# A change to a kernel

A Trainium2 kernel in raw Bass. Each change is traced through the code before it is run; then its result is given, and at the end why.

## The inputs

From the reference program:

~~~python
kernel_name = 'mk_flamingo_gated_d1_seqx_r8_21f7b5'
~~~

The reference program's inputs, by name, type and shape:

~~~text
x: float32 [64, 64, 256]
ctx_2048: float32 [64, 64, 256]
g_xattn: float32 [1]
g_ffn: float32 [1]
L0_xattn_Wq: float32 [256, 256]
L0_xattn_Wk: float32 [256, 256]
L0_xattn_Wv: float32 [256, 256]
L0_ffn_w_gate: float32 [1024, 256]
L0_ffn_w_up: float32 [1024, 256]
L0_ffn_w_down: float32 [256, 1024]
~~~

## The kernel

This version passes the check below.

~~~python
import concourse.bass as bass
from concourse import mybir
from contextlib import ExitStack
F32 = mybir.dt.float32
F32R = mybir.dt.float32r
F16 = mybir.dt.float16
BF16 = mybir.dt.bfloat16
I32 = mybir.dt.int32
ALU = mybir.AluOpType
ACT = mybir.ActivationFunctionType
AX = mybir.AxisListType
BATCH, SEQ, DIM = 64, 64, 256
HEADS, HD = 32, 8
HIDDEN = 1024
P = 128
PAIRS = BATCH * SEQ // P
GROUP = 4
GROUPS = PAIRS // GROUP
KD = DIM // P
CH = HIDDEN // P
GRP_T = 8
ROUNDS = 2
TPR = GRP_T // ROUNDS
VW = 2 * HD
KROW = 4 * HD
LN_EPS, RMS_EPS = 1e-5, 1e-6
RSQRT_BITS = float(0x5F3759DF - (1 << 22))
NEWTON = 3
SCALE = float(HD) ** -0.5
FFN_PIECES = [
    [("D", 0, 0), ("D", 0, 1), ("D", 1, 0), ("D", 1, 1), ("D", 2, 0), ("D", 2, 1)],
    [("D", 3, 0), ("D", 3, 1), ("G", 0), ("U", 0), ("G", 1), ("U", 1)],
    [("G", 2), ("U", 2), ("G", 3), ("U", 3), ("G", 4), ("U", 4)],
    [("G", 5), ("U", 5), ("G", 6), ("U", 6), ("G", 7), ("U", 7)],
]
FIRST_PIECES = [[], [(kind, c) for c in range(3) for kind in "GU"], [(kind, c) for c in range(3, 6) for kind in "GU"],
                [(kind, c) for c in range(6, CH) for kind in "GU"]]
class Step:
    def __init__(self, turn, half, q):
        self.turn, self.half, self.q = turn, half, q
        self.grp = turn * 2 + half
    def back(self, n):
        place = GROUP * self.half + self.q - n
        turns, place = divmod(place, 2 * GROUP)
        return Step(self.turn + turns, place // GROUP, place % GROUP)
    def exists(self):
        return 0 <= GROUP * self.grp + self.q < PAIRS
    def done(self, back=0, per=1):
        return self.grp * (GROUP * per) + per * (self.q - back + 1)
    def part(self, n, per):
        return self.grp * (GROUP * per) + (per * self.q + n)
    def group_count(self, per_group, back, extra=0):
        return self.grp * per_group + (extra - per_group * back)
    def pair(self):
        return GROUP * self.grp + self.q
    def ring(self, n):
        return (GROUP * self.half + self.q) % n
    def pieces(self):
        if self.grp == 1:
            return FIRST_PIECES[self.q] + [None] * (6 - len(FIRST_PIECES[self.q]))
        out = []
        for piece in FFN_PIECES[self.q]:
            back = 2 if piece[0] == "D" else 1
            ok = 0 <= self.grp - back < GROUPS
            out.append(piece if ok else None)
        return out
def slots(emit):
    for i in range(PAIRS + 2 * GROUP):
        group, q = divmod(i, GROUP)
        emit(Step(group // 2, group % 2, q))
def run(work, pair, *more):
    if pair.exists():
        work(pair, *more)
FIRST = Step(0, 0, 0)
def is_first(s):
    return (s.grp, s.q) == (0, 0)
FILL_PAIRS = 7
AHEAD = 2
def filling(s):
    return 0 <= GROUP * s.grp + s.q < FILL_PAIRS
def feeding(s):
    return GROUP * s.grp + s.q >= GROUP + 3
def wait(eng, sem, value):
    if not isinstance(value, int) or value > 0:
        eng.wait_ge(sem, value)
def flamingo_block(nc, x, ctx_in, g_attn, g_ffn, w_qkv, w_up, w_down, out):
    x_t = x.rearrange("(i t b) s d -> i t (b s) d", b=P // SEQ, t=2 * GROUP)
    c_t = ctx_in.rearrange("(i t b) s d -> i t (b s) d", b=P // SEQ, t=2 * GROUP)
    out_g = out.rearrange("(i g t b) s d -> i g (b s) t d", b=P // SEQ, t=GROUP, g=2)
    wqkv_d = w_qkv.rearrange("(k p) n -> p k n", p=P)
    wup_d = w_up.rearrange("(k p) n -> p k n", p=P)
    wdn_d = w_down.rearrange("(k p) n -> p k n", p=P)
    stack = ExitStack()
    with stack:
        def sb(name, shape, dt=F32):
            return stack.enter_context(nc.sbuf_tensor(name, shape, dt))
        def sem(name):
            return stack.enter_context(nc.semaphore(name))
        wqkv_hi, wqkv_lo = (sb(f"wqkv_{n}", [P, KD, 3 * DIM], F32R) for n in ("hi", "lo"))
        wup_hi, wup_lo = (sb(f"wup_{n}", [P, KD, 2 * HIDDEN], F32R) for n in ("hi", "lo"))
        wdn_hi, wdn_lo = (sb(f"wdn_{n}", [P, CH, DIM], F32R) for n in ("hi", "lo"))
        stage = sb("stage", [P, 2, 1024])
        ident32 = sb("ident32", [P, P])
        ident16 = sb("ident16", [P, P], F16)
        neg_half = sb("neg_half", [P, 1])
        one_and_half = sb("one_and_half", [P, 1])
        eps = sb("eps", [P, 1])
        gates = sb("gates", [P, 2])
        tgates = sb("tgates", [P, 2])
        ffn_gate = sb("ffn_gate", [P, 1])
        xbuf = sb("xbuf", [P, 8, DIM])
        cbuf = sb("cbuf", [P, 4, DIM])
        st1, mv1, ve1, rstd1 = sb("st1", [P, 6]), sb("mv1", [P, 2]), sb("ve1", [P, 1]), sb("rstd1", [P, 1])
        st2, mv2, ve2, rstd2 = sb("st2", [P, 6]), sb("mv2", [P, 2]), sb("ve2", [P, 1]), sb("rstd2", [P, 1])
        spare = sb("spare", [P, 2])
        xn = sb("xn", [P, 2, DIM])
        tT_hi, tT_lo = (sb(f"tT_{n}", [P, 2 * KD, P], F32R) for n in ("hi", "lo"))
        sq = sb("sq", [P, 2 * DIM])
        ss, half_ms, rqk, nt = (sb(n, [P, 2 * HEADS]) for n in ("ss", "half_ms", "rqk", "nt"))
        qk32 = sb("qk32", [P, 2 * DIM])
        q4 = sb("q4", [P, HEADS, 4, HD], F16)
        kz_flat = sb("kz", [P, GRP_T * 2 * 2 * 2 * KROW], F16)
        kz = kz_flat[:, :].rearrange("p (g a u z c d) -> p g a u z c d", a=2, u=2, z=2, c=4, d=HD)
        qT = sb("qT", [P, GRP_T, 2, SEQ], F16)
        kT = sb("kT", [P, 2, GRP_T, 2, SEQ], F16)
        vz_flat = sb("vz", [P, 2 * HEADS // 2 * 2 * 2 * VW])
        vz = vz_flat[:, :].rearrange("p (u t b a c) -> p u t b a c", u=2, b=2, a=2, c=VW)
        p32 = sb("p32", [P, ROUNDS, 2, 512])
        oT = sb("oT", [P, 512])
        asum = sb("asum", [P, DIM])
        rinv = sb("rinv", [P, HEADS])
        xr = sb("xr", [P, 8, DIM])
        yn = sb("yn", [P, 2, DIM])
        yT_hi, yT_lo = (sb(f"yT_{n}", [P, 2, KD, 512], F32R) for n in ("hi", "lo"))
        hb = sb("hb", [P, 3, 512])
        h_hi, h_lo = (sb(f"h_{n}", [P, CH, 512], F32R) for n in ("hi", "lo"))
        obuf = sb("obuf", [P, GROUP, DIM])
        bank = [stack.enter_context(nc.psum_tensor(f"bank{i}", [P, 512], F32)) for i in range(8)]
        ffn_ps = bank[0:3]
        tr_ps, qk_ps, o_ps = bank[3:6]
        s_ps = bank[6:8]
        def qk_bank(s):
            return ffn_ps[2] if filling(s) and s.q % 2 else qk_ps
        def v_ps(s):
            return (ffn_ps[0] if filling(s) else tr_ps)[:, 0:DIM]
        y_ps = s_ps[1][:, 0:DIM]
        def kz_rows(low, a):
            return kz[:, :, a, :, a, 2 * low:2 * low + 2, :]
        def k32(a):
            k = qk32[:, DIM:2 * DIM].rearrange("p (g u a d) -> p g u a d", u=2, a=2, d=HD)
            return k[:, :, :, a, :].unsqueeze(3).broadcast_to([P, GRP_T, 2, 2, HD])
        def ffn_bank(piece):
            kind, n = piece[0], piece[1]
            return ffn_ps[(n if kind == "D" else GROUP + 2 * n + (kind == "U")) % 3]
        names = """x_in0 x_in1 x_in2 x_in3 c_in0 c_in1 c_in2 c_in3 w_in0 w_in1 gate_in out_stored
            zeroed kz_zeroed ident_made const_made w_hi w_lo tanh_g gate_half
            bn1 mv1_done ve1_done rstd1_done xn_done tr_done tT_hi_done tT_lo_done qk_done v_done
            sq_done ss_done half_ms_done seeded newton nt1 nt2 nt3 norm_done hi_q hi_k lo_q lo_k qT_done kT_done
            v_taken s_done p_done pv_done oT_done o_done rinv_done attn_done x1_done bn2 mv2_done ve2_done rstd2_done yn_done
            y_tr yT_hi_done yT_lo_done up_done tanh_done gt_done h_done h_hi_done h_lo_done
            down_done out_ready""".split()
        S = {n: sem(n) for n in names}
        x_in = [S[f"x_in{i}"] for i in range(4)]
        c_in = [S[f"c_in{i}"] for i in range(4)]
        w_in = [S[f"w_in{i}"] for i in range(2)]
        pieces = [(wqkv_d[:, k, :], wqkv_hi[:, k, :], wqkv_lo[:, k, :]) for k in range(KD)]
        for k in range(KD):
            for u in range(2):
                c = slice(u * HIDDEN, (u + 1) * HIDDEN)
                pieces.append((wup_d[:, k, c], wup_hi[:, k, c], wup_lo[:, k, c]))
        for u in range(2):
            c = slice(4 * u, 4 * u + 4)
            flat = "p k n -> p (k n)"
            pieces.append((wdn_d[:, c, :], wdn_hi[:, c, :].rearrange(flat), wdn_lo[:, c, :].rearrange(flat)))
        QKV_PIECES, UP_PIECES = KD, 3 * KD
        def staged(i):
            return stage[:, i % 2, 0:pieces[i][1].shape[1]]
        def split_in_slot(s):
            i = QKV_PIECES + s.pair()
            return [i] if i < len(pieces) else []
        block = stack.enter_context(nc.Block())
        @block.sync
        def _(sp):
            def load_weights(i):
                if i >= 2:
                    sp.wait_ge(S["w_lo"], i - 1)
                dst = staged(i)
                if i >= UP_PIECES:
                    dst = dst.rearrange("p (k n) -> p k n", n=DIM)
                sp.dma_start(dst, pieces[i][0]).then_inc(w_in[i % 2], 16)
            def load_pair(s):
                pair = GROUP * s.half + s.q
                wait(sp, S["x1_done"], s.done(8))
                wait(sp, S["tr_done"], s.done(4))
                sp.dma_start(xbuf[:, s.ring(8), :], x_t[s.turn, pair, :, :]).then_inc(x_in[s.q], 16)
                sp.dma_start(cbuf[:, s.q, :], c_t[s.turn, pair, :, :]).then_inc(c_in[s.q], 16)
            def flip_q(s):
                wait(sp, S["s_done"], s.done(1, ROUNDS))
                sp.wait_ge(S["lo_q"], s.done())
                sp.dma_start(qT[:, :, :, :].rearrange("p g b n -> p g (b n)"), q4[:, :, :, :].rearrange("p h c d -> p (h c d)"),
                             transpose=True).then_inc(S["qT_done"], 16)
            def flip_k(s):
                sp.wait_ge(S["lo_k"], s.done())
                for b in range(2):
                    rows = slice(SEQ * b, SEQ * (b + 1))
                    sp.dma_start(kT[:, b, :, :, :].rearrange("p g a m -> p (g a) m"), kz_flat[rows, :],
                                 transpose=True).then_inc(S["kT_done"], 16)
            def emit(s):
                if s.pair() + AHEAD >= GROUP:
                    run(load_pair, s.back(-AHEAD))
                if QKV_PIECES <= s.pair() < len(pieces) - 2:
                    load_weights(s.pair() + 2)
                run(flip_q, s.back(2))
                run(flip_k, s.back(2))
            load_pair(Step(0, 0, 0))
            load_weights(0)
            load_weights(1)
            for q in range(1, GROUP):
                load_pair(Step(0, 0, q))
            for col, g in enumerate((g_attn, g_ffn)):
                sp.dma_start(gates[:, col:col + 1], g.partition_broadcast(P)).then_inc(S["gate_in"], 16)
            load_weights(2)
            load_weights(3)
            for i in range(PAIRS + 2):
                group, q = divmod(i, GROUP)
                emit(Step(group // 2, group % 2, q))
        @block.tensor
        def _(pe):
            mm = nc.tensor.matmul
            def product(o, left, right, first, last):
                (lh, ll), (rh, rl) = left, right
                mm(o, lh, rh, start=first, stop=False)
                mm(o, lh, rl, start=False, stop=False)
                return mm(o, ll, rh, start=False, stop=last)
            def transposes(s):
                pe.wait_ge(c_in[s.q], s.group_count(16, -1))
                if not filling(s.back(1)):
                    wait(pe, S["v_taken"], s.done(1))
                pe.wait_ge(S["xn_done"], s.done())
                for k in range(KD):
                    nc.tensor.transpose(tr_ps[:, k * P:(k + 1) * P], xn[:, s.ring(2), k * P:(k + 1) * P],
                                        ident32[:, :])
                for k in range(KD):
                    last = nc.tensor.transpose(tr_ps[:, (KD + k) * P:(KD + k + 1) * P],
                                               cbuf[:, s.q, k * P:(k + 1) * P], ident32[:, :])
                last.then_inc(S["tr_done"], 1)
            def project(s, part):
                if is_first(s):
                    pe.wait_ge(S["w_lo"], QKV_PIECES)
                pe.wait_ge(S["tT_hi_done"], s.done())
                pe.wait_ge(S["tT_lo_done"], s.done())
                def one(o, source, col):
                    for k in range(KD):
                        last = product(o, (tT_hi[:, KD * source + k, :], tT_lo[:, KD * source + k, :]),
                                       (wqkv_hi[:, k, col:col + DIM], wqkv_lo[:, k, col:col + DIM]),
                                       k == 0, k == KD - 1)
                    return last
                if part == "qk":
                    wait(pe, S["norm_done"], s.done(2 if filling(s) else 1))
                    one(qk_bank(s)[:, 0:DIM], 0, 0)
                    one(qk_bank(s)[:, DIM:2 * DIM], 1, DIM).then_inc(S["qk_done"], 1)
                else:
                    wait(pe, S["v_taken"], s.done(1))
                    one(v_ps(s), 1, 2 * DIM).then_inc(S["v_done"], 1)
            def scores(s, r):
                if r == 0:
                    pe.wait_ge(S["qT_done"], s.done(0, 16))
                    pe.wait_ge(S["kT_done"], s.done(0, 32))
                    wait(pe, S["p_done"], s.done(1, 2 * ROUNDS))
                    wait(pe, S["yT_lo_done"], s.done(2))
                else:
                    pe.wait_ge(S["p_done"], s.part(2, 2 * ROUNDS))
                for tt in range(TPR):
                    g = TPR * r + tt
                    for b in range(2):
                        for u in range(2):
                            rows = slice(SEQ * u, SEQ * (u + 1))
                            o = s_ps[u][:, :].rearrange("p (t b n) -> p t b n", t=TPR, b=2)
                            last = mm(o[:, tt, b, :], kT[rows, b, g, :, :].rearrange("p a m -> p (a m)"), qT[rows, g, b, :], start=True, stop=True)
                last.then_inc(S["s_done"], 1)
            def attend(s, r):
                if r == 0:
                    pe.wait_ge(S["v_taken"], s.done())
                    wait(pe, S["attn_done"], s.done(1))
                pe.wait_ge(S["p_done"], s.part(2 * r + 2, 2 * ROUNDS))
                for k in range(TPR // 2):
                    for b in range(2):
                        for j in range(4):
                            tt, u = 2 * k + j // 2, j % 2
                            t = 2 * (TPR * r + tt) + u
                            col = (TPR // 2 * r + k) * P + b * SEQ
                            last = mm(o_ps[32 * j:32 * j + 32, col:col + SEQ],
                                      vz[:, s.ring(2), t, b, :, :].rearrange("p a c -> p (a c)"),
                                      p32[:, r, u, tt * P + b * SEQ:tt * P + (b + 1) * SEQ], start=True, stop=True)
                last.then_inc(S["pv_done"], 1)
            def out_transposes(s):
                pe.wait_ge(S["oT_done"], s.done())
                for k in range(4):
                    cols = slice(k * P, (k + 1) * P)
                    last = nc.tensor.transpose(o_ps[:, cols], oT[:, cols], ident32[:, :])
                last.then_inc(S["o_done"], 1)
            def y_transposes(s):
                pe.wait_ge(S["yn_done"], s.done())
                pe.wait_ge(S["p_done"], s.done(-1, 2 * ROUNDS) if s.back(-1).exists() else 2 * ROUNDS * PAIRS)
                for k in range(KD):
                    last = nc.tensor.transpose(y_ps[:, k * P:(k + 1) * P], yn[:, s.ring(2), k * P:(k + 1) * P],
                                               ident32[:, :])
                last.then_inc(S["y_tr"], 1)
            def ffn_piece(s, i):
                piece = s.pieces()[i]
                if piece is None:
                    return
                if piece[0] == "D":
                    _, j, part = piece
                    if (j, part) == (0, 0):
                        pe.wait_ge(S["gt_done"], s.group_count(CH, 1))
                        if s.grp == 2:
                            pe.wait_ge(S["w_lo"], len(pieces))
                    if j >= 3 and part == 0:
                        pe.wait_ge(S["out_ready"], s.group_count(GROUP, 2, j - 2))
                    o = ffn_bank(piece)[:, 0:DIM]
                    tok = slice(j * P, (j + 1) * P)
                    for c in range(CH // 2 * part, CH // 2 * (part + 1)):
                        if j == 0:
                            pe.wait_ge(S["h_lo_done"], s.group_count(CH, 2, c + 1))
                        last = product(o, (h_hi[:, c, tok], h_lo[:, c, tok]), (wdn_hi[:, c, :], wdn_lo[:, c, :]),
                                       c == 0, c == CH - 1)
                    if part:
                        last.then_inc(S["down_done"], 1)
                    return
                up, c = piece[0] == "U", piece[1]
                if c == 0 and not up:
                    pe.wait_ge(S["yT_hi_done"], s.group_count(GROUP, 0))
                    pe.wait_ge(S["yT_lo_done"], s.group_count(GROUP, 0))
                    if s.grp == 1:
                        pe.wait_ge(S["w_lo"], UP_PIECES)
                n = 2 * c + up
                if s.grp == 1 and n == 1:
                    pe.wait_ge(S["norm_done"], FILL_PAIRS // 2 * 2)
                if s.grp == 1 and n == 2:
                    pe.wait_ge(S["v_taken"], FILL_PAIRS)
                if n < 3:
                    wait(pe, S["out_ready"], s.group_count(GROUP, 2, n + 2) if s.grp > 1 else 0)
                elif up:
                    pe.wait_ge(S["gt_done"], s.group_count(CH, 1, c))
                else:
                    pe.wait_ge(S["h_done"], s.group_count(CH, 1, c - 1))
                col = slice(up * HIDDEN + c * P, up * HIDDEN + (c + 1) * P)
                half = 1 - s.half
                for k in range(KD):
                    last = product(ffn_bank(piece)[:, :], (wup_hi[:, k, col], wup_lo[:, k, col]),
                                   (yT_hi[:, half, k, :], yT_lo[:, half, k, :]), k == 0, k == KD - 1)
                last.then_inc(S["up_done"], 1)
            pe.wait_ge(S["ident_made"], 2)
            def emit_filling(s):
                run(transposes, s)
                run(attend, s.back(3), 1)
                run(y_transposes, s.back(4))
                run(project, s, "qk")
                run(out_transposes, s.back(3))
                run(scores, s.back(2), 0)
                run(project, s, "v")
                run(scores, s.back(2), 1)
                run(attend, s.back(2), 0)
            def emit(s):
                if filling(s):
                    emit_filling(s)
                    return
                if not filling(s.back(1)):
                    run(project, s.back(1), "qk")
                run(attend, s.back(3), 1)
                run(y_transposes, s.back(4))
                if not filling(s.back(1)):
                    run(project, s.back(1), "v")
                ffn_piece(s.back(2), 0)
                run(out_transposes, s.back(3))
                run(transposes, s)
                run(scores, s.back(2), 0)
                ffn_piece(s.back(2), 1)
                ffn_piece(s.back(2), 2)
                run(scores, s.back(2), 1)
                run(attend, s.back(2), 0)
                ffn_piece(s.back(2), 3)
                ffn_piece(s.back(2), 4)
                ffn_piece(s.back(2), 5)
            slots(emit)
        @block.scalar
        def _(act):
            def split_weights(i):
                act.wait_ge(w_in[i % 2], 16 * (i // 2 + 1))
                nc.scalar.activation(pieces[i][1], staged(i), ACT.Copy).then_inc(S["w_hi"], 1)
            def split_more(s):
                for i in split_in_slot(s):
                    split_weights(i)
            def exps(s, r):
                act.wait_ge(S["s_done"], s.part(r + 1, ROUNDS))
                for u in range(2):
                    nc.scalar.activation(p32[:, r, u, :], s_ps[u][:, :], ACT.Exp, scale=SCALE).then_inc(S["p_done"], 1)
            def t_hi(s):
                act.wait_ge(S["tr_done"], s.done())
                nc.scalar.activation(tT_hi[:, :, :].rearrange("p k n -> p (k n)"), tr_ps[:, :],
                                     ACT.Copy).then_inc(S["tT_hi_done"], 1)
            def take_v(s):
                act.wait_ge(S["v_done"], s.done())
                wait(act, S["pv_done"], s.done(2, ROUNDS))
                for b in range(2):
                    heads = v_ps(s)[SEQ * b:SEQ * (b + 1), :].rearrange("p (t a d) -> p t a d", a=2, d=HD)
                    for a in range(2):
                        last = nc.scalar.activation(vz[SEQ * a:SEQ * (a + 1), s.ring(2), :, b, a, 0:HD], heads[:, :, a, :],
                                                    ACT.Copy)
                last.then_inc(S["v_taken"], 1)
            def squares(s):
                act.wait_ge(S["qk_done"], s.done())
                nc.scalar.activation(sq[:, :], qk_bank(s)[:, :], ACT.Square, scale=float(HD) ** -0.5).then_inc(S["sq_done"], 1)
            def y_hi(s):
                act.wait_ge(S["y_tr"], s.done())
                nc.scalar.activation(yT_hi[:, s.half, :, s.q * P:(s.q + 1) * P],
                                     y_ps.rearrange("p (k n) -> p k n", k=KD),
                                     ACT.Copy).then_inc(S["yT_hi_done"], 1)
            def k_high(s):
                act.wait_ge(S["norm_done"], s.done())
                wait(act, S["kT_done"], s.done(1, 32))
                for a in range(2):
                    last = nc.scalar.activation(kz_rows(0, a), k32(a), ACT.Copy)
                last.then_inc(S["hi_k"], 1)
            def take_oT(s):
                act.wait_ge(S["pv_done"], s.done(0, ROUNDS))
                nc.scalar.activation(oT[:, :], o_ps[:, :], ACT.Copy).then_inc(S["oT_done"], 1)
            def ffn_event(s, i):
                piece = s.pieces()[i]
                if piece is None or piece[0] == "D":
                    return
                c = piece[1]
                if piece[0] == "G":
                    act.wait_ge(S["up_done"], s.group_count(2 * CH, 1, 2 * c + 1))
                    wait(act, S["h_lo_done"], s.group_count(CH, 1, max(c - 2, 0)))
                    nc.scalar.activation(hb[:, c % 3, :], ffn_bank(piece)[:, :], ACT.Tanh,
                                         scale=0.5).then_inc(S["tanh_done"], 1)
                else:
                    act.wait_ge(S["h_done"], s.group_count(CH, 1, c + 1))
                    nc.scalar.activation(h_hi[:, c, :], hb[:, c % 3, :], ACT.Copy).then_inc(S["h_hi_done"], 1)
            def store_out(s):
                if s.grp >= 2:
                    if s.q == 1:
                        last = s.grp - 2 == GROUPS - 1
                        for j in range(GROUP) if last else (None,):
                            rows = slice(0, GROUP) if j is None else slice(j, j + 1)
                            act.wait_ge(S["out_ready"], s.group_count(GROUP, 2, rows.stop))
                            act.dma_start(out_g[s.turn - 1, s.half, :, rows, :],
                                          obuf[:, rows, :]).then_inc(S["out_stored"], 16)
                    elif s.q == 2:
                        act.wait_ge(S["out_stored"], s.group_count(16, 1))
            for i in range(QKV_PIECES):
                split_weights(i)
            def squash_gates():
                act.wait_ge(S["gate_in"], 32)
                nc.scalar.activation(tgates[:, :], gates[:, :], ACT.Tanh).then_inc(S["tanh_g"], 1)
            def emit_filling(s):
                if not is_first(s):
                    run(t_hi, s)
                run(take_oT, s.back(3))
                run(y_hi, s.back(4))
                run(take_v, s.back(1))
                run(squares, s)
                run(k_high, s.back(1))
                run(exps, s.back(2), 0)
                split_more(s)
                run(exps, s.back(2), 1)
            def emit(s):
                if filling(s):
                    emit_filling(s)
                    return
                if not filling(s.back(1)):
                    run(squares, s.back(1))
                run(take_oT, s.back(3))
                run(y_hi, s.back(4))
                run(take_v, s.back(1))
                ffn_event(s.back(2), 0)
                run(t_hi, s)
                run(exps, s.back(2), 0)
                ffn_event(s.back(2), 1)
                run(k_high, s.back(1))
                ffn_event(s.back(2), 2)
                store_out(s.back(2))
                run(exps, s.back(2), 1)
                ffn_event(s.back(2), 4)
                ffn_event(s.back(2), 3)
                ffn_event(s.back(2), 5)
            run(t_hi, FIRST)
            squash_gates()
            act.wait_ge(S["zeroed"], 2)
            act.wait_ge(S["kz_zeroed"], 1)
            slots(emit)
            act.wait_ge(S["out_stored"], 16 * (GROUPS - 1 + GROUP))
        @block.vector
        def _(dve):
            v = nc.vector
            v.memset(one_and_half[:, :], 1.5)
            v.memset(neg_half[:, :], -0.5).then_inc(S["const_made"], 1)
            v.memset(vz_flat[:, :], 0.0).then_inc(S["zeroed"], 1)
            def split_weights(i):
                dve.wait_ge(S["w_hi"], i + 1)
                v.tensor_tensor(pieces[i][2], staged(i), pieces[i][1].bitcast(F32), ALU.subtract).then_inc(S["w_lo"], 1)
            def split_more(s):
                for i in split_in_slot(s):
                    split_weights(i)
            def first_stats(s):
                dve.wait_ge(x_in[s.q], s.group_count(16, -1))
                v.bn_stats(st1[:, :], xbuf[:, s.ring(8), :]).then_inc(S["bn1"], 1)
            def first_mean(s):
                dve.wait_ge(S["bn1"], s.done())
                v.memset(spare[:, 0:1], 0.0)
                v.bn_aggr(mv1[:, :], st1[:, :]).then_inc(S["mv1_done"], 1)
            def first_norm(s):
                dve.wait_ge(S["rstd1_done"], s.done())
                v.tensor_scalar(xn[:, s.ring(2), :], xbuf[:, s.ring(8), :], mv1[:, 0:1], rstd1[:, 0:1],
                                ALU.subtract, ALU.mult).then_inc(S["xn_done"], 1)
            def t_lo(s):
                dve.wait_ge(S["tT_hi_done"], s.done())
                flat = "p k n -> p (k n)"
                v.tensor_tensor(tT_lo[:, :, :].rearrange(flat), tr_ps[:, :],
                                tT_hi[:, :, :].rearrange(flat).bitcast(F32), ALU.subtract).then_inc(S["tT_lo_done"], 1)
            def sums_of_squares(s):
                dve.wait_ge(S["sq_done"], s.done())
                v.tensor_reduce(ss[:, :], sq[:, :].rearrange("p (h d) -> p h d", d=HD), AX.X, ALU.add).then_inc(S["ss_done"], 1)
            def half_means(s):
                dve.wait_ge(S["ss_done"], s.done())
                v.tensor_scalar(half_ms[:, :], ss[:, :], RMS_EPS, 0.5, ALU.add, ALU.mult).then_inc(S["half_ms_done"], 1)
            def guess(s):
                dve.wait_ge(S["half_ms_done"], s.done())
                v.tensor_scalar(rqk[:, :].bitcast(I32), half_ms[:, :].bitcast(I32), -0.5, RSQRT_BITS,
                                ALU.mult, ALU.add).then_inc(S["seeded"], 1)
            def qk_norm(s):
                dve.wait_ge(S["newton"], s.done(0, NEWTON))
                wait(dve, S["lo_k"], s.done(1))
                v.tensor_tensor(qk32[:, :].rearrange("p (h d) -> p h d", d=HD),
                                qk_bank(s)[:, :].rearrange("p (h d) -> p h d", d=HD),
                                rqk[:, :].unsqueeze(2).broadcast_to([P, 2 * HEADS, HD]), ALU.mult).then_inc(S["norm_done"], 1)
            q32 = qk32[:, 0:DIM].rearrange("p (h d) -> p h d", d=HD).unsqueeze(2).broadcast_to([P, HEADS, 2, HD])
            def q_high(s):
                dve.wait_ge(S["norm_done"], s.done())
                wait(dve, S["qT_done"], s.done(1, 16))
                v.tensor_copy(q4[:, :, 0:4:2, :], q32).then_inc(S["hi_q"], 1)
            def q_low(s):
                dve.wait_ge(S["hi_q"], s.done())
                v.tensor_tensor(q4[:, :, 1:4:2, :], q32, q4[:, :, 0:4:2, :], ALU.subtract).then_inc(S["lo_q"], 1)
            def inverses(s):
                dve.wait_ge(S["o_done"], s.done())
                v.reciprocal(rinv[:, :], o_ps[:, :].rearrange("p (h c) -> p h c", c=VW)[:, :, HD]).then_inc(S["rinv_done"], 1)
            def normalize(s):
                dve.wait_ge(S["rinv_done"], s.done())
                v.tensor_tensor(asum[:, :].rearrange("p (h d) -> p h d", d=HD),
                                o_ps[:, :].rearrange("p (h c) -> p h c", c=VW)[:, :, 0:HD],
                                rinv[:, :].unsqueeze(2).broadcast_to([P, HEADS, HD]), ALU.mult).then_inc(S["attn_done"], 1)
            def residual(s):
                dve.wait_ge(S["attn_done"], s.done())
                v.scalar_tensor_tensor(out=xr[:, s.ring(8), :], in0=asum[:, :], scalar=tgates[:, 0:1], in1=xbuf[:, s.ring(8), :],
                                       op0=ALU.mult, op1=ALU.add).then_inc(S["x1_done"], 1)
            def second_stats(s):
                dve.wait_ge(S["x1_done"], s.done())
                v.bn_stats(st2[:, :], xr[:, s.ring(8), :]).then_inc(S["bn2"], 1)
            def second_mean(s):
                dve.wait_ge(S["bn2"], s.done())
                v.memset(spare[:, 1:2], 0.0)
                v.bn_aggr(mv2[:, :], st2[:, :]).then_inc(S["mv2_done"], 1)
            def second_norm(s):
                dve.wait_ge(S["rstd2_done"], s.done())
                v.tensor_scalar(yn[:, s.ring(2), :], xr[:, s.ring(8), :], mv2[:, 0:1], rstd2[:, 0:1],
                                ALU.subtract, ALU.mult).then_inc(S["yn_done"], 1)
            def y_lo(s):
                dve.wait_ge(S["yT_hi_done"], s.done())
                cols = slice(s.q * P, (s.q + 1) * P)
                v.tensor_tensor(yT_lo[:, s.half, :, cols], y_ps.rearrange("p (k n) -> p k n", k=KD),
                                yT_hi[:, s.half, :, cols].bitcast(F32), ALU.subtract).then_inc(S["yT_lo_done"], 1)
            def ffn_event(s, i):
                piece = s.pieces()[i]
                if piece is None:
                    return
                if piece[0] == "D":
                    _, j, part = piece
                    if part:
                        dve.wait_ge(S["down_done"], s.group_count(GROUP, 2, j + 1))
                        pair = GROUP * s.half + j
                        v.scalar_tensor_tensor(out=obuf[:, j, :], in0=ffn_bank(piece)[:, 0:DIM], scalar=ffn_gate[:, 0:1],
                                               in1=xr[:, pair, :], op0=ALU.mult, op1=ALU.add).then_inc(S["out_ready"], 1)
                    return
                c = piece[1]
                buf = hb[:, c % 3, :]
                if piece[0] == "G":
                    dve.wait_ge(S["tanh_done"], s.group_count(CH, 1, c + 1))
                    v.scalar_tensor_tensor(out=buf, in0=buf, scalar=1.0, in1=ffn_bank(piece)[:, :],
                                           op0=ALU.add, op1=ALU.mult).then_inc(S["gt_done"], 1)
                else:
                    dve.wait_ge(S["up_done"], s.group_count(2 * CH, 1, 2 * c + 2))
                    dve.wait_ge(S["gt_done"], s.group_count(CH, 1, c + 1))
                    v.tensor_tensor(buf, buf, ffn_bank(piece)[:, :], ALU.mult).then_inc(S["h_done"], 1)
            def ones_and_zeros():
                dve.wait_ge(S["zeroed"], 1)
                for a in range(2):
                    last = v.memset(vz[SEQ * a:SEQ * (a + 1), :, :, :, a, HD], 1.0)
                last.then_inc(S["zeroed"], 1)
                v.memset(kz_flat[:, :], 0.0).then_inc(S["kz_zeroed"], 1)
            def halve_gate():
                dve.wait_ge(S["tanh_g"], 1)
                v.tensor_scalar(ffn_gate[:, :], tgates[:, 1:2], 0.5, None, ALU.mult).then_inc(S["gate_half"], 1)
                dve.wait_ge(S["gate_half"], 1)
            def emit_filling(s):
                run(first_stats, s.back(-1))
                run(first_mean, s.back(-1))
                run(second_norm, s.back(4))
                if not is_first(s):
                    run(t_lo, s)
                run(y_lo, s.back(4))
                run(first_norm, s.back(-1))
                run(qk_norm, s.back(1))
                run(q_high, s.back(1))
                run(q_low, s.back(1))
                run(inverses, s.back(3))
                run(normalize, s.back(3))
                run(sums_of_squares, s)
                run(half_means, s)
                run(guess, s)
                run(residual, s.back(3))
                run(second_stats, s.back(3))
                run(second_mean, s.back(3))
                split_more(s)
            def emit(s):
                if filling(s):
                    emit_filling(s)
                    return
                if filling(s.back(1)):
                    run(second_norm, s.back(4))
                else:
                    run(first_stats, s)
                    run(first_mean, s)
                    run(sums_of_squares, s.back(1))
                    run(half_means, s.back(1))
                    run(guess, s.back(1))
                    run(first_norm, s)
                run(y_lo, s.back(4))
                ffn_event(s.back(2), 0)
                run(inverses, s.back(3))
                run(normalize, s.back(3))
                run(residual, s.back(3))
                run(t_lo, s)
                ffn_event(s.back(2), 1)
                if not feeding(s):
                    run(second_stats, s.back(3))
                    run(second_mean, s.back(3))
                run(qk_norm, s.back(1))
                run(q_high, s.back(1))
                run(q_low, s.back(1))
                if feeding(s):
                    run(second_stats, s.back(3))
                    run(second_mean, s.back(3))
                ffn_event(s.back(2), 2)
                ffn_event(s.back(2), 3)
                run(second_norm, s.back(3))
                ffn_event(s.back(2), 4)
                ffn_event(s.back(2), 5)
            run(first_stats, FIRST)
            run(first_mean, FIRST)
            run(first_norm, FIRST)
            ones_and_zeros()
            for i in range(QKV_PIECES):
                split_weights(i)
            run(t_lo, FIRST)
            halve_gate()
            slots(emit)
        @block.gpsimd
        def _(pool):
            g = nc.gpsimd
            g.memset(eps[:, :], LN_EPS)
            g.memset(ident32[:, :], 0.0).then_inc(S["const_made"], 1)
            g.memset(ident16[:, :], 0.0).then_inc(S["const_made"], 1)
            pool.wait_ge(S["const_made"], 3)
            for ident in (ident32, ident16):
                g.affine_select(out=ident[:, :], in_=ident[:, :], compare_op=ALU.not_equal, fill=1.0, base=0,
                                pattern=[[-1, P]], channel_multiplier=1).then_inc(S["ident_made"], 1)
            def variance(s, mv, ve, n):
                pool.wait_ge(S["mv" + n + "_done"], s.done())
                g.tensor_tensor(ve[:, :], mv[:, 1:2], eps[:, 0:1], ALU.add).then_inc(S["ve" + n + "_done"], 1)
            def rstd(s, ve, r, n):
                pool.wait_ge(S["ve" + n + "_done"], s.done())
                g.tensor_tensor(r[:, :], ve[:, :], neg_half[:, 0:1], ALU.pow).then_inc(S["rstd" + n + "_done"], 1)
            def newton(s, n):
                if n == 0:
                    pool.wait_ge(S["seeded"], s.done())
                else:
                    pool.wait_ge(S["newton"], s.part(n, NEWTON))
                g.tensor_tensor(nt[:, :], half_ms[:, :], rqk[:, :], ALU.mult).then_inc(S["nt1"], 1)
                pool.wait_ge(S["nt1"], s.part(n + 1, NEWTON))
                g.tensor_tensor(nt[:, :], nt[:, :], rqk[:, :], ALU.mult).then_inc(S["nt2"], 1)
                pool.wait_ge(S["nt2"], s.part(n + 1, NEWTON))
                g.tensor_tensor(nt[:, :], one_and_half[:, 0:1].broadcast_to([P, 2 * HEADS]), nt[:, :],
                                ALU.subtract).then_inc(S["nt3"], 1)
                pool.wait_ge(S["nt3"], s.part(n + 1, NEWTON))
                g.tensor_tensor(rqk[:, :], rqk[:, :], nt[:, :], ALU.mult).then_inc(S["newton"], 1)
            def k_low(s):
                pool.wait_ge(S["hi_k"], s.done())
                for a in range(2):
                    last = g.tensor_tensor(kz_rows(1, a), k32(a), kz_rows(0, a), ALU.subtract)
                last.then_inc(S["lo_k"], 1)
            def h_rest(s, i):
                piece = s.pieces()[i]
                if piece is None or piece[0] != "U":
                    return
                c = piece[1]
                pool.wait_ge(S["h_hi_done"], s.group_count(CH, 1, c + 1))
                g.tensor_tensor(h_lo[:, c, :], hb[:, c % 3, :], h_hi[:, c, :].bitcast(F32), ALU.subtract).then_inc(S["h_lo_done"], 1)
            def emit_filling(s):
                run(newton, s.back(1), 1)
                run(variance, s.back(-1), mv1, ve1, "1")
                run(rstd, s.back(-1), ve1, rstd1, "1")
                run(newton, s.back(1), 2)
                run(k_low, s.back(1))
                run(newton, s, 0)
                run(variance, s.back(3), mv2, ve2, "2")
                run(rstd, s.back(3), ve2, rstd2, "2")
            def emit(s):
                if filling(s):
                    emit_filling(s)
                    return
                if not filling(s.back(1)):
                    run(variance, s, mv1, ve1, "1")
                    run(rstd, s, ve1, rstd1, "1")
                    run(newton, s.back(1), 0)
                run(newton, s.back(1), 1)
                run(newton, s.back(1), 2)
                if feeding(s):
                    run(k_low, s.back(1))
                run(variance, s.back(3), mv2, ve2, "2")
                run(rstd, s.back(3), ve2, rstd2, "2")
                if not feeding(s):
                    run(k_low, s.back(1))
                h_rest(s.back(2), 1)
                h_rest(s.back(2), 3)
                h_rest(s.back(2), 5)
            run(variance, FIRST, mv1, ve1, "1")
            run(rstd, FIRST, ve1, rstd1, "1")
            slots(emit)
def kernel(x, ctx_2048, g_xattn, g_ffn, L0_xattn_Wq, L0_xattn_Wk, L0_xattn_Wv,
           L0_ffn_w_gate, L0_ffn_w_up, L0_ffn_w_down):
    import numpy as np
    import concourse.bacc as bacc
    from concourse.bass_utils import run_bass_kernel_spmd
    kv = np.concatenate([np.asarray(L0_xattn_Wk), np.asarray(L0_xattn_Wv)], axis=0)
    w_qkv = np.concatenate([np.asarray(L0_xattn_Wq), kv[0::2], kv[1::2]], axis=0).T
    w_up = np.concatenate([np.asarray(L0_ffn_w_gate), np.asarray(L0_ffn_w_up)], axis=0).T
    arrays = {
        "x": x, "ctx_in": ctx_2048, "g_attn": g_xattn, "g_ffn": g_ffn,
        "w_qkv": w_qkv, "w_up": w_up, "w_down": np.asarray(L0_ffn_w_down).T,
    }
    nc = bacc.Bacc("TRN2", target_bir_lowering=False, num_devices=1)
    args = []
    for name, a in arrays.items():
        a = arrays[name] = np.ascontiguousarray(a)
        args.append(nc.dram_tensor(name, a.shape, mybir.dt.from_np(a.dtype), kind="ExternalInput").ap())
    args.append(nc.dram_tensor("out", (BATCH, SEQ, DIM), F32, kind="ExternalOutput").ap())
    flamingo_block(nc, *args)
    r = run_bass_kernel_spmd(nc, [arrays], core_ids=[0])
    return r.results[0]["out"]
~~~

## The check

Each version is built for the chip and then run in the instruction-level simulator with its race detector on. The run must end, and the outputs must be finite and agree with the reference within bounds. A version can fail by a data race, a semaphore race, a deadlock, NaN or inf, wrong values, a read of memory that it has not written, or a refusal by the build. The simulator fills memory that was never written with NaN and refuses most reads of bytes that still belong to an earlier tile.

## Change 1, to the kernel above

~~~diff
--- before.py
+++ after.py
@@ -78,6 +78,16 @@
 AHEAD = 2
 def filling(s):
     return 0 <= GROUP * s.grp + s.q < FILL_PAIRS
+def lends_kz(s):
+    return filling(s) and s.q % 2 == 1
+def lends_qkT(s):
+    return filling(s) and s.q % 2 == 1 and s.pair() < FILL_PAIRS - 2
+def kz_before(s):
+    return 2 if filling(s) else 1
+def qkT_before(s):
+    return 1 if s.pair() >= FILL_PAIRS - 2 else 2
+def landed(s, per):
+    return per * (s.pair() // 2 + 1)
 def feeding(s):
     return GROUP * s.grp + s.q >= GROUP + 3
 def wait(eng, sem, value):
@@ -119,10 +129,9 @@
         ss, half_ms, rqk, nt = (sb(n, [P, 2 * HEADS]) for n in ("ss", "half_ms", "rqk", "nt"))
         qk32 = sb("qk32", [P, 2 * DIM])
         q4 = sb("q4", [P, HEADS, 4, HD], F16)
-        kz_flat = sb("kz", [P, GRP_T * 2 * 2 * 2 * KROW], F16)
-        kz = kz_flat[:, :].rearrange("p (g a u z c d) -> p g a u z c d", a=2, u=2, z=2, c=4, d=HD)
-        qT = sb("qT", [P, GRP_T, 2, SEQ], F16)
-        kT = sb("kT", [P, 2, GRP_T, 2, SEQ], F16)
+        kz_own = sb("kz", [P, GRP_T * 2 * 2 * 2 * KROW], F16)
+        qT_own = sb("qT", [P, GRP_T * 2 * SEQ], F16)
+        kT_own = sb("kT", [P, 2 * GRP_T * 2 * SEQ], F16)
         vz_flat = sb("vz", [P, 2 * HEADS // 2 * 2 * 2 * VW])
         vz = vz_flat[:, :].rearrange("p (u t b a c) -> p u t b a c", u=2, b=2, a=2, c=VW)
         p32 = sb("p32", [P, ROUNDS, 2, 512])
@@ -135,6 +144,9 @@
         hb = sb("hb", [P, 3, 512])
         h_hi, h_lo = (sb(f"h_{n}", [P, CH, 512], F32R) for n in ("hi", "lo"))
         obuf = sb("obuf", [P, GROUP, DIM])
+        kz_lent = obuf[:, :, :].rearrange("p j n -> p (j n)").bitcast(F16)
+        lent = hb[:, :, :].rearrange("p j n -> p (j n)").bitcast(F16)
+        kT_lent, qT_lent = lent[:, 0:2 * GRP_T * 2 * SEQ], lent[:, 2 * GRP_T * 2 * SEQ:3 * GRP_T * 2 * SEQ]
         bank = [stack.enter_context(nc.psum_tensor(f"bank{i}", [P, 512], F32)) for i in range(8)]
         ffn_ps = bank[0:3]
         tr_ps, qk_ps, o_ps = bank[3:6]
@@ -144,8 +156,15 @@
         def v_ps(s):
             return (ffn_ps[0] if filling(s) else tr_ps)[:, 0:DIM]
         y_ps = s_ps[1][:, 0:DIM]
-        def kz_rows(low, a):
-            return kz[:, :, a, :, a, 2 * low:2 * low + 2, :]
+        def kz_of(s):
+            return kz_lent if lends_kz(s) else kz_own[:, :]
+        def qT_of(s):
+            return qT_lent if lends_qkT(s) else qT_own[:, :]
+        def kT_of(s):
+            return kT_lent if lends_qkT(s) else kT_own[:, :]
+        def kz_rows(s, low, a):
+            rows = kz_of(s).rearrange("p (g a u z c d) -> p g a u z c d", a=2, u=2, z=2, c=4, d=HD)
+            return rows[:, :, a, :, a, 2 * low:2 * low + 2, :]
         def k32(a):
             k = qk32[:, DIM:2 * DIM].rearrange("p (g u a d) -> p g u a d", u=2, a=2, d=HD)
             return k[:, :, :, a, :].unsqueeze(3).broadcast_to([P, GRP_T, 2, 2, HD])
@@ -155,7 +174,7 @@
         names = """x_in0 x_in1 x_in2 x_in3 c_in0 c_in1 c_in2 c_in3 w_in0 w_in1 gate_in out_stored
             zeroed kz_zeroed ident_made const_made w_hi w_lo tanh_g gate_half
             bn1 mv1_done ve1_done rstd1_done xn_done tr_done tT_hi_done tT_lo_done qk_done v_done
-            sq_done ss_done half_ms_done seeded newton nt1 nt2 nt3 norm_done hi_q hi_k lo_q lo_k qT_done kT_done
+            sq_done ss_done half_ms_done seeded newton nt1 nt2 nt3 norm_done hi_q hi_k lo_q lo_k qT_done0 qT_done1 kT_done0 kT_done1
             v_taken s_done p_done pv_done oT_done o_done rinv_done attn_done x1_done bn2 mv2_done ve2_done rstd2_done yn_done
             y_tr yT_hi_done yT_lo_done up_done tanh_done gt_done h_done h_hi_done h_lo_done
             down_done out_ready""".split()
@@ -163,6 +182,7 @@
         x_in = [S[f"x_in{i}"] for i in range(4)]
         c_in = [S[f"c_in{i}"] for i in range(4)]
         w_in = [S[f"w_in{i}"] for i in range(2)]
+        qT_done, kT_done = ([S[f"{n}T_done{i}"] for i in range(2)] for n in "qk")
         pieces = [(wqkv_d[:, k, :], wqkv_hi[:, k, :], wqkv_lo[:, k, :]) for k in range(KD)]
         for k in range(KD):
             for u in range(2):
@@ -195,16 +215,17 @@
                 sp.dma_start(xbuf[:, s.ring(8), :], x_t[s.turn, pair, :, :]).then_inc(x_in[s.q], 16)
                 sp.dma_start(cbuf[:, s.q, :], c_t[s.turn, pair, :, :]).then_inc(c_in[s.q], 16)
             def flip_q(s):
-                wait(sp, S["s_done"], s.done(1, ROUNDS))
+                wait(sp, S["s_done"], s.done(qkT_before(s), ROUNDS))
                 sp.wait_ge(S["lo_q"], s.done())
-                sp.dma_start(qT[:, :, :, :].rearrange("p g b n -> p g (b n)"), q4[:, :, :, :].rearrange("p h c d -> p (h c d)"),
-                             transpose=True).then_inc(S["qT_done"], 16)
+                sp.dma_start(qT_of(s).rearrange("p (g n) -> p g n", g=GRP_T), q4[:, :, :, :].rearrange("p h c d -> p (h c d)"),
+                             transpose=True).then_inc(qT_done[s.q % 2], 16)
             def flip_k(s):
                 sp.wait_ge(S["lo_k"], s.done())
                 for b in range(2):
                     rows = slice(SEQ * b, SEQ * (b + 1))
-                    sp.dma_start(kT[:, b, :, :, :].rearrange("p g a m -> p (g a) m"), kz_flat[rows, :],
-                                 transpose=True).then_inc(S["kT_done"], 16)
+                    half = kT_of(s).rearrange("p (b r m) -> p b r m", b=2, m=SEQ)[:, b, :, :]
+                    sp.dma_start(half, kz_of(s)[rows, :],
+                                 transpose=True).then_inc(kT_done[s.q % 2], 16)
             def emit(s):
                 if s.pair() + AHEAD >= GROUP:
                     run(load_pair, s.back(-AHEAD))
@@ -264,19 +285,21 @@
                     one(v_ps(s), 1, 2 * DIM).then_inc(S["v_done"], 1)
             def scores(s, r):
                 if r == 0:
-                    pe.wait_ge(S["qT_done"], s.done(0, 16))
-                    pe.wait_ge(S["kT_done"], s.done(0, 32))
+                    pe.wait_ge(qT_done[s.q % 2], landed(s, 16))
+                    pe.wait_ge(kT_done[s.q % 2], landed(s, 32))
                     wait(pe, S["p_done"], s.done(1, 2 * ROUNDS))
                     wait(pe, S["yT_lo_done"], s.done(2))
                 else:
                     pe.wait_ge(S["p_done"], s.part(2, 2 * ROUNDS))
+                qT = qT_of(s).rearrange("p (g b n) -> p g b n", g=GRP_T, b=2)
+                kT = kT_of(s).rearrange("p (b g n) -> p b g n", b=2, g=GRP_T)
                 for tt in range(TPR):
                     g = TPR * r + tt
                     for b in range(2):
                         for u in range(2):
                             rows = slice(SEQ * u, SEQ * (u + 1))
                             o = s_ps[u][:, :].rearrange("p (t b n) -> p t b n", t=TPR, b=2)
-                            last = mm(o[:, tt, b, :], kT[rows, b, g, :, :].rearrange("p a m -> p (a m)"), qT[rows, g, b, :], start=True, stop=True)
+                            last = mm(o[:, tt, b, :], kT[rows, b, g, :], qT[rows, g, b, :], start=True, stop=True)
                 last.then_inc(S["s_done"], 1)
             def attend(s, r):
                 if r == 0:
@@ -419,9 +442,9 @@
                                      ACT.Copy).then_inc(S["yT_hi_done"], 1)
             def k_high(s):
                 act.wait_ge(S["norm_done"], s.done())
-                wait(act, S["kT_done"], s.done(1, 32))
+                wait(act, kT_done[(s.q - kz_before(s)) % 2], landed(s.back(kz_before(s)), 32))
                 for a in range(2):
-                    last = nc.scalar.activation(kz_rows(0, a), k32(a), ACT.Copy)
+                    last = nc.scalar.activation(kz_rows(s, 0, a), k32(a), ACT.Copy)
                 last.then_inc(S["hi_k"], 1)
             def take_oT(s):
                 act.wait_ge(S["pv_done"], s.done(0, ROUNDS))
@@ -461,10 +484,10 @@
                 run(take_oT, s.back(3))
                 run(y_hi, s.back(4))
                 run(take_v, s.back(1))
+                split_more(s)
                 run(squares, s)
                 run(k_high, s.back(1))
                 run(exps, s.back(2), 0)
-                split_more(s)
                 run(exps, s.back(2), 1)
             def emit(s):
                 if filling(s):
@@ -489,7 +512,7 @@
             run(t_hi, FIRST)
             squash_gates()
             act.wait_ge(S["zeroed"], 2)
-            act.wait_ge(S["kz_zeroed"], 1)
+            act.wait_ge(S["kz_zeroed"], 2)
             slots(emit)
             act.wait_ge(S["out_stored"], 16 * (GROUPS - 1 + GROUP))
         @block.vector
@@ -539,7 +562,7 @@
             q32 = qk32[:, 0:DIM].rearrange("p (h d) -> p h d", d=HD).unsqueeze(2).broadcast_to([P, HEADS, 2, HD])
             def q_high(s):
                 dve.wait_ge(S["norm_done"], s.done())
-                wait(dve, S["qT_done"], s.done(1, 16))
+                wait(dve, qT_done[(s.q - 1) % 2], landed(s.back(1), 16))
                 v.tensor_copy(q4[:, :, 0:4:2, :], q32).then_inc(S["hi_q"], 1)
             def q_low(s):
                 dve.wait_ge(S["hi_q"], s.done())
@@ -599,7 +622,8 @@
                 for a in range(2):
                     last = v.memset(vz[SEQ * a:SEQ * (a + 1), :, :, :, a, HD], 1.0)
                 last.then_inc(S["zeroed"], 1)
-                v.memset(kz_flat[:, :], 0.0).then_inc(S["kz_zeroed"], 1)
+                v.memset(kz_own[:, :], 0.0).then_inc(S["kz_zeroed"], 1)
+                v.memset(kz_lent, 0.0).then_inc(S["kz_zeroed"], 1)
             def halve_gate():
                 dve.wait_ge(S["tanh_g"], 1)
                 v.tensor_scalar(ffn_gate[:, :], tgates[:, 1:2], 0.5, None, ALU.mult).then_inc(S["gate_half"], 1)
@@ -615,11 +639,11 @@
                 run(qk_norm, s.back(1))
                 run(q_high, s.back(1))
                 run(q_low, s.back(1))
-                run(inverses, s.back(3))
-                run(normalize, s.back(3))
                 run(sums_of_squares, s)
                 run(half_means, s)
                 run(guess, s)
+                run(inverses, s.back(3))
+                run(normalize, s.back(3))
                 run(residual, s.back(3))
                 run(second_stats, s.back(3))
                 run(second_mean, s.back(3))
@@ -699,7 +723,7 @@
             def k_low(s):
                 pool.wait_ge(S["hi_k"], s.done())
                 for a in range(2):
-                    last = g.tensor_tensor(kz_rows(1, a), k32(a), kz_rows(0, a), ALU.subtract)
+                    last = g.tensor_tensor(kz_rows(s, 1, a), k32(a), kz_rows(s, 0, a), ALU.subtract)
                 last.then_inc(S["lo_k"], 1)
             def h_rest(s, i):
                 piece = s.pieces()[i]
~~~

### Trace

1. The hunks in order.
 - Helpers `lends_kz`, `lends_qkT`, `kz_before`, `qkT_before`, `landed`: choose buffers and wait distances per pair.
 - `kz_own`, `qT_own`, `kT_own` are the old tensors with flat shapes.
 - `kz_lent` is `obuf` seen as F16. `kT_lent` and `qT_lent` are slices of `hb` seen as F16.
 - `kz_of`, `qT_of`, `kT_of`, `kz_rows(s, ...)`: selection per pair.
 - Semaphores `qT_done` and `kT_done` are each split in two by parity.
 - `flip_q` waits on `s_done` at distance `qkT_before(s)`; `flip_k` takes the new views.
 - `scores` waits on the parity semaphores and builds its own views.
 - `k_high` waits on kT of the pair `kz_before` back; `q_high` waits on the parity semaphore.
 - ACT filling: `split_more` moves ahead of `squares`.
 - `kz_zeroed` is awaited at 2, with a second memset of `kz_lent`.
 - DVE filling: `inverses` and `normalize` move behind `guess`.
 - `k_low` passes `s`.

2. Sizes. `kz_own` is 8*2*2*2*32 = 2048 F16; `obuf` is 4*256 fp32 = 2048 F16 when halved. `hb` is 1536 fp32 = 3072 F16; kT takes 2*8*2*64 = 2048 and qT takes the other 1024. Both fit exactly. SBUF does not grow. The tensors from `kz` to `obuf` have rows that are multiples of 128 bytes (`rinv` is 128, `asum` 1024), so the lent views start at the same offset modulo 32 as `kz`, and the kT/qT split falls at byte 4096 of `hb`. The Trainium skill's DMA page asks 32-byte alignment and 2-byte dtype for a crossbar transpose, which matches.

3. Views. Old `kT[:, b]` was (g a) by m = 16 by 64; "p (b r m)" with b=2, m=64 gives r=16, the same. The reader's "p (b g n)" has n=128, equal to (a m). qT as (g n), n=128, is read as (g b n) with n=64. Layouts agree. The bitcast runs on one contiguous dimension; halving the element size doubles the count.

4. Which pairs borrow? `filling` covers 0..6. kz lent: 1, 3, 5; own: 0, 2, 4, 6, 7 and on. qT/kT lent: 1, 3; own: 0, 2, 4, 5, 6 and on.

5. Reuse of kz. `k_high` of pair 2 waits on pair 0, pair 3 on pair 1, pair 5 on 3, pair 6 on 4; pair 7 is not filling, so it waits on pair 6, the last own user. For pair 0, back(2) is pair -2, `landed` = 32*(-1+1) = 0 and no wait is issued; pair 1 gives -1//2 = -1, again 0. Every predecessor in the same buffer is covered.

6. Reuse of qT/kT. `flip_q(2)`: grp 0, 2*(2-2+1) = 2, pair 0's two rounds. Pair 3: 4, through pair 1. Pair 4: 8+2*(-1) = 6, through pair 2. Pair 5 uses own right after pair 4, and `qkT_before` is 1: 8+2*1 = 10, through pair 4. Pair 6: 12, through pair 5. `flip_k` has no wait of its own, but follows `flip_q` on the SP queue behind that blocking wait.

7. Can two pairs' increments meet one wait? `flip_k(0)` and `flip_k(1)` may now be in flight together, but count on different semaphores. On `kT_done0`, pair 2 adds only after `lo_k(2)`, which follows `k_high(2)` waiting for 32, and after `s_done` shows that pair 0's scores met their wait. Pair 4's 96 is met before pair 6 adds, since `flip_q(6)` waits for s_done of pair 5. On `kT_done1`, pair 7's flips wait for pair 6's scores, behind pair 5's. For `qT_done`, `q_high(s)` waits for pair s-1, before `lo_q(s+1)` permits that parity again. The counts, 16 and 32 times (pair//2+1), are right: pair 6 awaits 64 and 128.

8. Concurrent transposes: all are issued from SP, one stream. The Trainium skill's DMA page names corruption only between different streams.

9. Is `hb` touched by the FFN while lent? Tanh first writes it for a group-1 piece with q=1, pair 5, slot 7. It waits on `up_done`, which PE posts after `scores(3)` in slot 5; ACT also took s_done of pair 3 in `exps(3, 1)`. The tensor page states that matmuls complete in program order. Groups 0 and below yield None, so no earlier FFN access exists.

10. Is `obuf` touched while lent? The first `out_ready` write comes from a group-2 D piece, slot 10, behind `down_done`, posted on PE after `scores(5)` awaited kT of pair 5 in slot 7, hence after the DMAs read `kz_lent`. `store_out` comes later still.

11. Uninitialised bytes: DVE zeroes all 2048 F16 of `kz_lent`; ACT awaits `kz_zeroed` 2 before any `k_high`. Pairs 1, 3, 5 overwrite the same hi and low positions, so the zeros stay. `k_low` follows `hi_k`. Both halves b of kT and all of qT are written by DMA before `scores`.

12. Removed ordering: `k_high(1)` no longer waits for kT of pair 0. `qk32` is still guarded by `lo_k` of the previous pair; `q4` by `q_high`'s wait on qT of s-1. Nothing else leaned on it.

13. Does the moved `split_more` close a cycle? Slot s splits piece s+2. In slot 4, piece 6 needs SP's slot-4 load, behind `flip_q(1)`/`flip_k(1)` (lo_q and lo_k from slot 2) and `load_pair(6)` (tr_done of pair 2), then w_lo >= 5, at the end of DVE slot 2. In slot 5, piece 7 needs `flip_q(2)` (s_done of pair 0, lo_q of slot 3) and w_lo >= 6, the end of DVE slot 3. All lie in earlier slots; pieces 2 and 3 were loaded in the prologue on w_lo 1 and 2. Slot 5 is the last split. No cycle.

14. DVE reorder: `guess(s)` needs `squares(s)`, which needs `qk_done(s)`. PE does that projection before `out_transposes(s-3)`, and its waits include `tT_lo_done` of s, from `t_lo(s)` ahead of `guess(s)` on DVE, and norm_done of s-2, slot s-1. `take_v(s-1)` ahead needs pv_done of s-3, which PE issues before the projection. `attend(s-2, 0)`, which awaits attn_done of s-3, is last in PE's slot. y_transposes(s-4) needs `second_norm`, early in DVE's slot. No cycle.
 `rqk` and `half_ms`: `qk_norm(s-1)` has already awaited the third Newton step and precedes `guess(s)`. `sq` is safe: the projection waits for `t_lo(s)`, after the previous `sums_of_squares` on DVE.

15. PSUM: neighbouring filling pairs still alternate `ffn_ps[2]` and `qk_ps`. The delayed `inverses` reads `o_ps` after o_done, and PE's next write there waits on attn_done.

16. Leftover names: no reader of `kz_flat`, `kz` or `S["qT_done"]` remains; `for n in "qk"` forms names present in the list.

17. No fault was found. The riskiest new access is the DMA into `hb` for pair 3; the `up_done` wait before Tanh closes it. The handover of pair 5 to `qT_own` is closed by `qkT_before` returning 1. A small risk rests on the builder's treatment of the size-changing bitcast. The forecast is a pass.

Verdict before the run: it passes the check (chance of passing: 87 in 100).

### Result

The version passed the check.

## Why change 1 passed

A near version failed with a data race:

~~~text
RaceCondition: Single-core race (core 0)
WRITE(qT) without proper synchronization with prior op READ(qT) which is PE instruction #427, but this WRITE is only synchronized with PE instructions through #410. The current op is SDMA packets on HWDGE queue of SP (qSPDynamicHW) engines 0,1,2,3,4,5,6,7,8,9,10,11,12,13,14,15 (#45 on engine 0).
Prior Instruction I-901 :  PE Matmult wait:S[yT_lo_done]>=3 out=[dt.float32@bank6_set:[[512, 128], [1, 64]]] in=[dt.float16@qT_set:[[1024, 64], [1, 64]], dt.float16@kT_set:[[2048, 64], [1, 128]]] start_tensor_calc=True stop_tensor_calc=True tile_size=(64, 128) tile_position=(0, 0) 
[cut]
~~~

From that version to this one:

~~~diff
--- before.py
+++ after.py
@@ -86,5 +86,5 @@
     return 2 if filling(s) else 1
 def qkT_before(s):
-    return 1 if s.pair() > FILL_PAIRS - 2 else 2
+    return 1 if s.pair() >= FILL_PAIRS - 2 else 2
 def landed(s, per):
     return per * (s.pair() // 2 + 1)
~~~

The easiest break is the handover of `qT_own` from pair 4 to pair 5. `lends_qkT` needs an odd pair with `s.pair() < FILL_PAIRS - 2`, so with `FILL_PAIRS = 7` only pairs 1 and 3 borrow. Pairs 4 and 5 both use `qT_own` and `kT_own`, so alternation ends at pair 5. `flip_q` must then wait for pair 4's scores: `>=` makes `qkT_before` return 1, and `s.done(1, ROUNDS)` is 8 + 2*1 = 10, both rounds of pairs 0 to 4.

The near version's `>` returns 2 for pair 5. Its wait is 8, which covers only pairs 0 to 3, so the transpose could overwrite qT under pair 4's matmuls. The message fits: WRITE(qT) from SP's queue against a PE READ(qT) carrying `yT_lo_done>=3`. In `scores` that is `s.done(2)`, which gives 3 for pair 4. The reader is thus identified. The message does not name the writer's pair, but the two versions differ only in `qkT_before` for pair 5, so the writer is pair 5's `flip_q`. `flip_k` has no `s_done` wait of its own and relies on the same line; its race was not run.

The rule, from the code and the message: a write into a shared buffer must be ordered after its last reader, here by a wait that stands ahead of the write on its queue. The pass settles nothing about the chip.

The trace in hindsight. The forecast was right. Step 6 decided it: "`qkT_before` is 1: 8+2*1 = 10, through pair 4", which recounts correctly and is the near version's only difference. One sentence of step 6 is too broad: `flip_k` does wait, on `lo_k`; what it lacks is a wait on `s_done`, and the step's conclusion stands. No other false step was found. Step 17 put the DMA into `hb` for pair 3 first and the pair 5 handover second; the near run shows the handover is the one that failed one character away. The pass settles, for build and simulator, the doubt about the size-changing bitcast in step 17, and agrees with the cycle checks of steps 13 and 14. Step 2's offset argument relies on addresses that the printed lines do not give; nothing here tests it on a chip.

To carry over. Where a change alternates buffers for some pairs and then returns to one, list which buffer each pair uses and check that the wait distance changes at exactly the first pair that repeats its predecessor's buffer.
